# Key running sum on split float32r operands, with the V projection moved to another PSUM bank

A Trainium2 kernel in raw Bass, reviewed for correctness before it was run.

## The reference

~~~python
import numpy as np
import jax
import jax.numpy as jnp
def _softmax(x, axis=-1):
    return jax.nn.softmax(x, axis=axis)
def _gelu(x):
    return jax.nn.gelu(x, approximate=True)
def _silu(x):
    return jax.nn.silu(x)
def _sigmoid(x):
    return jax.nn.sigmoid(x)
def _layernorm(x, axis=-1, eps=1e-05):
    m = jnp.mean(x, axis=axis, keepdims=True)
    v = jnp.var(x, axis=axis, keepdims=True)
    return (x - m) / jnp.sqrt(v + eps)
def _scatter_add(tgt, idx, src, axis=0):
    return tgt.at[idx].add(src)
def _segment_sum(src, seg, n):
    return jax.ops.segment_sum(src, seg, n)
kernel_name = 'mk_seq_postln_d1_jaxref_r4_9938ad'
def setup_inputs(seed: int=0):
    np.random.seed(seed)
    _w = jnp.asarray
    def _L0_attn_setup():
        import jax, jax.numpy as jnp
        import numpy as np
        DIM = 256
        HEADS = 16
        HEAD_DIM = DIM // HEADS
        SCALE = float(HEAD_DIM ** (-0.25))
        ROPE_BASE = 10000.0
        def apply_rope(x):
            B, N, H, D = x.shape
            half = D // 2
            inv_freq = 1.0 / ROPE_BASE ** (jnp.arange(half, dtype=jnp.float32) / half)
            freqs = jnp.arange(N, dtype=jnp.float32)[:, None] * inv_freq[None, :]
            cos = jnp.cos(freqs)[None, :, None, :].astype(x.dtype)
            sin = jnp.sin(freqs)[None, :, None, :].astype(x.dtype)
            x1, x2 = (x[..., :half], x[..., half:])
            return jnp.concatenate([x1 * cos - x2 * sin, x1 * sin + x2 * cos], axis=-1)
        key = jax.random.key(seed)
        k1, k2, k3 = jax.random.split(key, 3)
        x = jax.random.normal(k1, (4, 1024, DIM), dtype=jnp.float32)
        w_qkv = jax.random.normal(k2, (DIM, 3 * DIM), dtype=jnp.float32) * 0.02
        w_out = jax.random.normal(k3, (DIM, DIM), dtype=jnp.float32) * 0.02
        return {'x': x, 'w_qkv': w_qkv, 'w_out': w_out}
    _L0_attn_in = _L0_attn_setup()
    def _L0_ffn_setup():
        import jax, jax.numpy as jnp
        import numpy as np
        TOP_K = 32
        TEMPERATURE = 1.0
        PARAM_SCALE = 0.02
        def _compose_weight(logits, A, B):
            vals, idx = jax.lax.top_k(logits, TOP_K)
            w = jax.nn.softmax(vals / TEMPERATURE)
            A_sel = A[idx]
            B_sel = B[idx]
            return jnp.einsum('k,kir,kro->io', w, A_sel, B_sel)
        key = jax.random.key(seed)
        ks = jax.random.split(key, 7)
        B, S, D, F, P, R = (2, 256, 256, 1024, 64, 64)
        x = jax.random.normal(ks[0], (B, S, D), dtype=jnp.float32)
        fc1_A = jax.random.normal(ks[1], (P, D, R), dtype=jnp.float32) * PARAM_SCALE
        fc1_B = jax.random.normal(ks[2], (P, R, F), dtype=jnp.float32) * PARAM_SCALE
        fc2_A = jax.random.normal(ks[3], (P, F, R), dtype=jnp.float32) * PARAM_SCALE
        fc2_B = jax.random.normal(ks[4], (P, R, D), dtype=jnp.float32) * PARAM_SCALE
        fc1_logits = jax.random.normal(ks[5], (P,), dtype=jnp.float32)
        fc2_logits = jax.random.normal(ks[6], (P,), dtype=jnp.float32)
        return {'x': x, 'fc1_A': fc1_A, 'fc1_B': fc1_B, 'fc2_A': fc2_A, 'fc2_B': fc2_B, 'fc1_logits': fc1_logits, 'fc2_logits': fc2_logits}
    _L0_ffn_in = _L0_ffn_setup()
    _d = {'L0_attn_x': _L0_attn_in['x'], 'L0_attn_w_qkv': _L0_attn_in['w_qkv'], 'L0_attn_w_out': _L0_attn_in['w_out'], 'L0_ffn_fc1_A': _L0_ffn_in['fc1_A'], 'L0_ffn_fc1_B': _L0_ffn_in['fc1_B'], 'L0_ffn_fc2_A': _L0_ffn_in['fc2_A'], 'L0_ffn_fc2_B': _L0_ffn_in['fc2_B'], 'L0_ffn_fc1_logits': _L0_ffn_in['fc1_logits'], 'L0_ffn_fc2_logits': _L0_ffn_in['fc2_logits']}
    _x0 = _d['L0_attn_x']
    _d['L0_attn_x'] = jax.random.normal(jax.random.fold_in(jax.random.key(seed), 1), (8, 1024, 256), dtype=_x0.dtype)
    del _x0
    return _d
def reference(L0_attn_x, L0_attn_w_qkv, L0_attn_w_out, L0_ffn_fc1_A, L0_ffn_fc1_B, L0_ffn_fc2_A, L0_ffn_fc2_B, L0_ffn_fc1_logits, L0_ffn_fc2_logits):
    def _L0_attn_ref(x, w_qkv, w_out):
        import jax, jax.numpy as jnp
        import numpy as np
        DIM = 256
        HEADS = 16
        HEAD_DIM = DIM // HEADS
        SCALE = float(HEAD_DIM ** (-0.25))
        ROPE_BASE = 10000.0
        def apply_rope(x):
            B, N, H, D = x.shape
            half = D // 2
            inv_freq = 1.0 / ROPE_BASE ** (jnp.arange(half, dtype=jnp.float32) / half)
            freqs = jnp.arange(N, dtype=jnp.float32)[:, None] * inv_freq[None, :]
            cos = jnp.cos(freqs)[None, :, None, :].astype(x.dtype)
            sin = jnp.sin(freqs)[None, :, None, :].astype(x.dtype)
            x1, x2 = (x[..., :half], x[..., half:])
            return jnp.concatenate([x1 * cos - x2 * sin, x1 * sin + x2 * cos], axis=-1)
        B, N, D = x.shape
        qkv = x @ w_qkv
        q, k, v = jnp.split(qkv, 3, axis=-1)
        q = q.reshape(B, N, HEADS, HEAD_DIM)
        k = k.reshape(B, N, HEADS, HEAD_DIM)
        v = v.reshape(B, N, HEADS, HEAD_DIM)
        q = apply_rope(q)
        k = apply_rope(k)
        q = jax.nn.elu(q * SCALE) + 1.0
        k = jax.nn.elu(k * SCALE) + 1.0
        qT = jnp.moveaxis(q, 1, 0)
        kT = jnp.moveaxis(k, 1, 0)
        vT = jnp.moveaxis(v, 1, 0)
        kv0 = jnp.zeros((B, HEADS, HEAD_DIM, HEAD_DIM), dtype=q.dtype)
        ks0 = jnp.zeros((B, HEADS, HEAD_DIM), dtype=q.dtype)
        def step(carry, qkv_t):
            kv, ks = carry
            qt, kt, vt = qkv_t
            kv = kv + jnp.einsum('bhd,bhm->bhdm', kt, vt)
            ks = ks + kt
            denom = jnp.maximum(jnp.einsum('bhd,bhd->bh', qt, ks), 1e-06)
            out_t = jnp.einsum('bhd,bhdm->bhm', qt, kv) / denom[..., None]
            return ((kv, ks), out_t)
        _, outT = jax.lax.scan(step, (kv0, ks0), (qT, kT, vT))
        out = jnp.moveaxis(outT, 0, 1).reshape(B, N, D)
        return out @ w_out
    def _L0_ffn_ref(x, fc1_A, fc1_B, fc2_A, fc2_B, fc1_logits, fc2_logits):
        import jax, jax.numpy as jnp
        import numpy as np
        TOP_K = 32
        TEMPERATURE = 1.0
        PARAM_SCALE = 0.02
        def _compose_weight(logits, A, B):
            vals, idx = jax.lax.top_k(logits, TOP_K)
            w = jax.nn.softmax(vals / TEMPERATURE)
            A_sel = A[idx]
            B_sel = B[idx]
            return jnp.einsum('k,kir,kro->io', w, A_sel, B_sel)
        W1 = _compose_weight(fc1_logits, fc1_A, fc1_B)
        W2 = _compose_weight(fc2_logits, fc2_A, fc2_B)
        h = jax.nn.gelu(jnp.einsum('bsd,df->bsf', x, W1))
        return jnp.einsum('bsf,fd->bsd', h, W2)
    x = L0_attn_x
    x = _layernorm(x + _L0_attn_ref(x, L0_attn_w_qkv, L0_attn_w_out), axis=-1)
    x = _layernorm(x + _L0_ffn_ref(x, L0_ffn_fc1_A, L0_ffn_fc1_B, L0_ffn_fc2_A, L0_ffn_fc2_B, L0_ffn_fc1_logits, L0_ffn_fc2_logits), axis=-1)
    return x
_drawn_inputs = setup_inputs
def setup_inputs(seed=0):
    import zlib
    import numpy as np
    out = dict(_drawn_inputs(seed))
    spreads = {}
    factors = {'L0_attn_w_qkv': 6.397,
     'L0_attn_w_out': 6.432,
     'L0_ffn_fc1_A': 8.0,
     'L0_ffn_fc1_B': 8.0,
     'L0_ffn_fc2_A': 8.0,
     'L0_ffn_fc2_B': 8.0,
     'L0_ffn_fc1_logits': 8.0,
     'L0_ffn_fc2_logits': 8.0}
    for name, (base, spread) in spreads.items():
        noise = np.random.default_rng([zlib.crc32(name.encode()), seed]).standard_normal(out[name].shape)
        drawn = base * np.exp(spread * noise) if base else spread * noise
        out[name] = jnp.asarray(drawn.astype(out[name].dtype))
    for name, factor in factors.items():
        out[name] = (out[name] * factor).astype(out[name].dtype)
    return out
~~~

## The kernel before

This version passed the check below.

Parts that the change does not touch are left out, as marked.

~~~python
from contextlib import ExitStack
import concourse.bass as bass
from concourse import mybir
F32 = mybir.dt.float32
F32R = mybir.dt.float32r
U32 = mybir.dt.uint32
ALU = mybir.AluOpType
ACT = mybir.ActivationFunctionType
AX = mybir.AxisListType
P = 128
BATCH, SEQ, DIM = 8, 1024, 256
HEADS, HD = 16, 16
HALF = 64
TILES = BATCH * SEQ // P
TILES_PER_SEQ = SEQ // P
KT = DIM // P
FFN = 1024
PRIMS, TOPK, RANK = 64, 32, 64
PAIRS = TOPK // 2
SLOTS = 4
ROUNDS = PAIRS // SLOTS
GROUP = 4
GROUPS = TILES // GROUP
FB = FFN // P
RING = 4
SPLITS = 2
LN_EPS = 1e-5
DEN_MIN = 1e-6
NEG = -3.0e38
CONSTS = dict(tri=P, tri_rest=P, score_mask=HALF, head_mask=P, ident=P, even=1, odd=1)
# ... lines 31 to 36 left out
def build_program(nc, xT, x, w_qkv, w_out, consts, rope_table, logits, factors, out):
    with ExitStack() as ctx:
        def sb(name, shape, dt=F32):
            return ctx.enter_context(nc.sbuf_tensor(name, shape, dt))
        def sem(name):
            return ctx.enter_context(nc.semaphore(name))
        psum = ctx.enter_context(nc.psum_tensor("psum", [P, 8, 512], F32))
        bank = [psum[:, i, :] for i in range(8)]
        stream = sb("stream", [P, TILES, DIM])
        cols, ncols = const_columns()
        const_sb = sb("const_sb", [P, ncols])
        def const(name):
            return const_sb[:, cols[name][0]:cols[name][1]]
        wqkv_hl = sb("wqkv_hl", [P, 2, KT, 3 * DIM], F32R)
        wout_hl = sb("wout_hl", [P, 2, KT, DIM], F32R)
# ... lines 52 to 59 left out
        top_scaled = sb("top_scaled", [2, TOPK])
        factor_w = sb("factor_w", [P, 2, PAIRS])
        xT_in = sb("xT_in", [P, 2, DIM])
        rope_tab = sb("rope_tab", [P, TILES_PER_SEQ, 2 * HD])
        scratch = sb("scratch", [P, 5, 2 * DIM])
        rope_cos, rope_sin, roped, feat_exp, feat_relu = (scratch[:, i] for i in range(5))
        feat = sb("feat", [P, 2, 2 * DIM])
        v_pad = sb("v_pad", [P, 2, HEADS, 2 * HD])
        den_prod = sb("den_prod", [P, DIM])
        den = sb("den", [P, HEADS])
        den_max = sb("den_max", [P, HEADS])
        den_inv = sb("den_inv", [P, HEADS])
        q_norm = sb("q_norm", [P, DIM])
        qT = sb("qT", [P, KT, P])
        qT_heads = sb("qT_heads", [P, KT, 2, P])
        kT = sb("kT", [P, KT, P])
        state_sb = sb("state_sb", [P, 2, KT, P])
        scores_sb = sb("scores_sb", [P, 4, 4, HALF])
        oT = sb("oT", [P, KT, P])
        fence_out = sb("fence_out", [P, 1])
        stats1 = sb("stats1", [P, TILES, 6])
        mean1 = sb("mean1", [P, TILES])
        moment_sum, moment_dif, moment_m2, moment_var, moment_sq = (
# ... lines 83 to 99 left out
        x1_group = scratch[:, 2:4].rearrange("p a b -> p (a b)").rearrange("p (t d) -> p t d", t=GROUP)
        x1T_hl = wqkv_hl[:].rearrange("p a k n -> p (a k n)")[:, 0:2 * KT * GROUP * P]\
            .rearrange("p (a k n) -> p a k n", a=2, k=KT)
        stats2 = sb("stats2", [P, GROUP, 6])
        mean2 = sb("mean2", [P, GROUP])
        var2 = sb("var2", [P, GROUP])
        rstd2 = sb("rstd2", [P, GROUP])
        b_qk, b_y, b_acc, b_o = bank[0:4]
        b_ksum, b_state = b_acc[:, 0:DIM], b_acc[:, DIM:2 * DIM]
        b_v = b_o[:, DIM:2 * DIM]
        b_scores = psum[:, 4:8, :]
        b_kT, b_qT = bank[6][:, 0:DIM], bank[7][:, 0:DIM]
        def flat(a):
            return a.rearrange("p a d -> p (a d)")
        s_logits, s_const, s_rope, s_wout = (sem(n) for n in (
            "logits_loaded", "const_loaded", "rope_loaded", "wout_loaded"))
        s_wqkv = [sem(f"wqkv_loaded{k}") for k in range(KT)]
        s_xin = [sem("xin_loaded0"), sem("xin_loaded1")]
        s_res = [sem("residual_loaded0"), sem("residual_loaded1")]
        s_slot = [sem(f"slot_loaded{s}") for s in range(SLOTS)]
        (topk_step, topk_done, top_exp_done, top_w_done, bcast_ready, factor_w_ready, zeroed, w_high, w_low) = (
            sem(n) for n in ("topk_step", "topk_done", "top_exp_done", "top_w_done", "bcast_ready",
                             "factor_w_ready", "zeroed", "w_high", "w_low"))
        (x_high, x_low, qk_ready, v_ready, qk_used, v_used, roped_ready, exp_done, relu_done, feat_ready,
         carry_ready, ksum_ready, ksum_used, den_done, den_max_done, den_inv_done, qnorm_ready,
         state_ready, mid_ready, own_done, kT_psum, qT_psum, kT_ready, qT_ready, scores_ready,
         scores_masked, o_ready, o_high, o_used, o_low, y_ready, y_used, stats1_ready) = (sem(n) for n in (
             "x_high", "x_low", "qk_ready", "v_ready", "qk_used", "v_used", "roped_ready", "exp_done", "relu_done",
             "feat_ready", "carry_ready", "ksum_ready", "ksum_used", "den_done", "den_max_done", "den_inv_done",
             "qnorm_ready", "state_ready", "mid_ready", "own_done", "kT_psum", "qT_psum",
             "kT_ready", "qT_ready", "scores_ready", "scores_masked", "o_ready", "o_high", "o_used", "o_low",
             "y_ready", "y_used", "stats1_ready"))
        (factor_high, factor_low, pair_summed, moment_step, w1_high, w1_low, w2_high, w2_low, var1_ready,
         rstd1_ready) = (sem(n) for n in (
             "factor_high", "factor_low", "pair_summed", "moment_step", "w1_high", "w1_low",
             "w2_high", "w2_low", "var1_ready", "rstd1_ready"))
        (x1_ready, x1_copied, x1T_psum, x1T_high, x1T_low, h_psum, h_act, h_low, y2_psum, y2_added,
# ... lines 137 to 141 left out
        def tile_loop(engine, step):
# ... lines 143 to 146 left out
            for t in range(TILES - 3, TILES):
                step(t, t % 2, t // 2 + 1)
        def at(t, least):
            return t >= least if isinstance(t, int) else least <= 1
        def before(t, end):
            return t < end if isinstance(t, int) else True
        def group_loop(engine, step):
            step(0, True, True)
            with engine.Fori(1, GROUPS - 2) as g:
                step(g, True, True)
# ... lines 157 to 161 left out
        def _(sp):
# ... lines 163 to 169 left out
            for k in range(KT):
                sp.dma_start(raw_qkv[:, k * 3 * DIM:(k + 1) * 3 * DIM], qkv_rows[:, k, :]).then_inc(s_wqkv[k], 16)
                load_tile(k, k)
            sp.dma_start(const_sb[:], consts).then_inc(s_const, 16)
            sp.dma_start(rope_tab[:], rope_table).then_inc(s_rope, 16)
            sp.dma_start(raw_out.rearrange("p (k n) -> p k n", k=KT), w_out.rearrange("(k p) n -> p k n", p=P))\
                .then_inc(s_wout, 16)
            def gather(fc, n, s, first):
                if not first:
                    sp.wait_ge(factor_low, fc * PAIRS + n - SLOTS + 1)
                for half in range(2):
                    k = sp.value_load(top_idx[fc:fc + 1, bass.ds(2 * n + half, 1)], min_val=0, max_val=PRIMS - 1)
                    sp.dma_start(slot[half * RANK:(half + 1) * RANK, s, :],
                                 factors[fc][bass.ds(k, 1)].rearrange("a r c -> (a r) c")).then_inc(s_slot[s], 16)
            def next_tile(t, p):
                sp.wait_ge(x_low, t - 1)
                load_tile(t, p)
            next_tile(2, 0)
# ... lines 188 to 206 left out
            with sp.Fori(1, ROUNDS) as r:
                for s in range(SLOTS):
                    gather(1, r * SLOTS + s, s, False)
            result_out = out.rearrange("(g t p) d -> g p t d", t=GROUP, p=P)
            def group_step(g, has_next, has_third):
# ... lines 212 to 217 left out
            sp.wait_ge(stored, 16 * GROUPS)
        @block.gpsimd
        def _(pool):
            def rope_sum(n):
                pool.wait_ge(qk_used, n + 1)
                if at(n, 1):
                    pool.wait_ge(relu_done, n)
                nc.gpsimd.tensor_tensor(roped, rope_cos, rope_sin, ALU.add).then_inc(roped_ready, 1)
            def split_x(n, p):
                pool.wait_ge(x_high, n + 1)
                nc.gpsimd.tensor_tensor(xT_low[:, p], xT_in[:, p], xT_high[:, p].bitcast(F32),
                                        ALU.subtract).then_inc(x_low, 1)
            def split_o(n):
                pool.wait_ge(o_used, n + 1)
                if at(n, 1):
                    pool.wait_ge(y_ready, n)
                nc.gpsimd.tensor_tensor(oT_low, oT[:], oT_high.bitcast(F32), ALU.subtract).then_inc(o_low, 1)
            def step(t, parity, number):
                if before(t, TILES - 1):
                    rope_sum(t + 1)
                if at(t, 1):
                    split_o(t - 1)
                if before(t, TILES - 3):
                    split_x(t + 3, 1 - parity)
            nc.gpsimd.memset(v_pad[:], 0.0).then_inc(zeroed, 1)
            nc.gpsimd.memset(exponent[:], -0.5).then_inc(zeroed, 1)
            split_x(0, 0)
            split_x(1, 1)
            rope_sum(0)
            split_x(2, 0)
            tile_loop(pool, step)
            split_o(TILES - 1)
            pool.wait_ge(var1_ready, 1)
            pool.wait_ge(zeroed, 2)
            nc.gpsimd.tensor_tensor(rstd1[:], var1[:], exponent[:], ALU.pow).then_inc(rstd1_ready, 1)
            with pool.Fori(0, GROUPS) as g:
                pool.wait_ge(var2_ready, g + 1)
                nc.gpsimd.tensor_tensor(rstd2[:], var2[:], exponent[:, 0:GROUP], ALU.pow).then_inc(rstd2_ready, 1)
        @block.scalar
        def _(act):
            copy = nc.scalar.activation
            def split_x(n, p, loads):
                act.wait_ge(s_xin[p], 16 * loads)
                if not (isinstance(n, int) and n < 2):
                    act.wait_ge(v_ready, n - 1)
                copy(xT_high[:, p], xT_in[:, p], ACT.Copy).then_inc(x_high, 1)
            def move_v(n, p):
                act.wait_ge(v_ready, n + 1)
                if isinstance(n, int) and n < 2:
                    act.wait_ge(zeroed, 2)
                dst = v_pad[:, p].rearrange("k (a b) c -> k a (b c)", b=2)
                dst = dst.rearrange("k a (b c) -> k a b c", c=HD)[:, :, 0:4:3, :]
                copy(dst, b_v.rearrange("k (a b c) -> k a b c", b=2, c=HD), ACT.Copy).then_inc(v_used, 1)
            def features(n):
                act.wait_ge(roped_ready, n + 1)
                if at(n, 1):
                    act.wait_ge(feat_ready, n)
                copy(feat_exp, roped, ACT.Exp).then_inc(exp_done, 1)
                copy(feat_relu, roped, ACT.Relu).then_inc(relu_done, 1)
            def move_o(n):
                act.wait_ge(o_ready, n + 1)
                if at(n, 1):
                    act.wait_ge(y_ready, n)
                o = b_o[:, 0:DIM].rearrange("p (k n) -> p k n", k=KT)
                copy(oT_high, o, ACT.Copy).then_inc(o_high, 1)
                copy(oT[:], o, ACT.Copy).then_inc(o_used, 1)
            def step(t, parity, number):
                act.wait_ge(kT_psum, t + 1)
                copy(kT[:], b_kT.rearrange("p (k n) -> p k n", k=KT), ACT.Copy).then_inc(kT_ready, 1)
                if at(t, 1):
                    move_o(t - 1)
                if before(t, TILES - 1):
                    features(t + 1)
                    move_v(t + 1, 1 - parity)
                act.wait_ge(qT_psum, t + 1)
                q = b_qT.rearrange("p (k n) -> p k n", k=KT)
                copy(qT_heads[:, :, 0, :], q, ACT.Copy, scale=const("even")).then_inc(qT_ready, 1)
                copy(qT_heads[:, :, 1, :], q, ACT.Copy, scale=const("odd")).then_inc(qT_ready, 1)
                copy(qT[:], q, ACT.Copy).then_inc(qT_ready, 1)
                if before(t, TILES - 3):
                    split_x(t + 3, 1 - parity, number + 2 if parity == 1 else number + 1)
            split_x(0, 0, 1)
            for k in range(KT):
                act.wait_ge(s_wqkv[k], 16)
                copy(wqkv_hl[:, 0, k, :], raw_qkv[:, k * 3 * DIM:(k + 1) * 3 * DIM], ACT.Copy).then_inc(w_high, 1)
            split_x(1, 1, 1)
            act.wait_ge(s_wout, 16)
            copy(wout_hl[:, 0].rearrange("p k n -> p (k n)"), raw_out, ACT.Copy).then_inc(w_high, 1)
            act.wait_ge(s_const, 16)
            act.wait_ge(topk_done, 1)
            nc.scalar.activation(top_exp[:], top_val[:], ACT.Exp, bias=neg_max[:, 0:1],
                                 accum_out=top_sum[:]).then_inc(top_exp_done, 1)
            features(0)
            move_v(0, 0)
            split_x(2, 0, 2)
            tile_loop(act, step)
            def move_x1T(g, first_bank):
                for k in range(KT):
                    act.wait_ge(x1T_psum, 2 * g + k + 1)
                    copy(x1T_hl[:, 0, k, :], bank[first_bank + k], ACT.Copy).then_inc(x1T_high, 1)
            def split_factors(fc, n, s):
                act.wait_ge(s_slot[s], 32 * (fc * ROUNDS + n + 1))
                pair = fc * PAIRS + n * SLOTS + s
                if not (isinstance(n, int) and fc == 0 and n == 0 and s < SPLITS):
                    act.wait_ge(pair_summed, pair - SPLITS + 1)
                copy(factor_hl[:, 0, s % SPLITS, DIM:], slot[:, s, DIM:], ACT.Copy)
                copy(factor_hl[:, 0, s % SPLITS, 0:DIM], slot[:, s, 0:DIM], ACT.Copy,
                     scale=factor_w[:, fc, bass.ds(n * SLOTS + s, 1)]).then_inc(factor_high, 1)
            act.wait_ge(factor_w_ready, 1)
            for s in range(SLOTS):
                split_factors(0, 0, s)
                if s == SPLITS - 1:
                    move_o(TILES - 1)
            with act.Fori(1, ROUNDS) as n:
                for s in range(SLOTS):
                    split_factors(0, n, s)
            for s in range(SLOTS):
                split_factors(1, 0, s)
                if s == 0:
                    act.wait_ge(pair_summed, PAIRS)
                copy(w1_hl[:, 0, s // 2, s % 2 * 512:(s % 2 + 1) * 512], bank[s], ACT.Copy).then_inc(w1_high, 1)
            move_x1T(0, 0)
            with act.Fori(1, ROUNDS) as n:
                for s in range(SLOTS):
                    split_factors(1, n, s)
            act.wait_ge(pair_summed, 2 * PAIRS)
            for k in range(2):
                copy(w2_hl[:, 0, 4 * k:4 * k + 4, :].rearrange("p (c f) n -> p c (f n)", c=2),
                     psum[:, 4 + 2 * k:6 + 2 * k, :], ACT.Copy).then_inc(w2_high, 1)
            def group_step(g, has_next, has_third):
                for f in range(FB):
                    act.wait_ge(h_psum, g * FB + f + 1)
                    if f == 0 and starts_late(g):
                        act.wait_ge(y2_psum, g * GROUP)
                    copy(hT_hl[:, 0, f, :], bank[f % RING], ACT.Gelu_apprx_tanh)
                    if f >= 2 or starts_late(g):
                        act.wait_ge(h_low, g * FB + f - 1)
                    copy(gelu_out[:, f % 2], bank[f % RING], ACT.Gelu_apprx_tanh).then_inc(h_act, 1)
                if has_next:
                    move_x1T(g + 1, 4)
            group_loop(act, group_step)
        @block.vector
        def _(dve):
# ... lines 361 to 378 left out
            for k in range(KT):
                dve.wait_ge(w_high, k + 1)
                nc.vector.tensor_tensor(wqkv_hl[:, 1, k, :], raw_qkv[:, k * 3 * DIM:(k + 1) * 3 * DIM],
                                        wqkv_hl[:, 0, k, :].bitcast(F32), ALU.subtract).then_inc(w_low, 1)
            dve.wait_ge(s_rope, 16)
            dve.wait_ge(s_const, 16)
            def rope(n):
                dve.wait_ge(qk_ready, n + 1)
                if at(n, 1):
                    dve.wait_ge(roped_ready, n)
                qk = b_qk.rearrange("p (h c) -> p h c", c=HD)
                position = n % TILES_PER_SEQ
# ... lines 391 to 393 left out
                for i, (a, b) in enumerate(((0, half), (half, 0))):
                    sin = rope_tab[:, bass.ds(position, 1), HD + a:HD + a + half].broadcast_to([P, 2 * HEADS, half])
                    last = nc.vector.tensor_tensor(rope_sin.rearrange("p (h c) -> p h c", c=HD)[:, :, a:a + half],
                                                   qk[:, :, b:b + half], sin, ALU.mult)
                last.then_inc(qk_used, 1)
            def finish_features(n, p):
                dve.wait_ge(exp_done, n + 1)
                dve.wait_ge(relu_done, n + 1)
                nc.vector.scalar_tensor_tensor(out=feat[:, p, :], in0=feat_exp, scalar=1.0, in1=feat_relu,
                                               op0=ALU.min, op1=ALU.add).then_inc(feat_ready, 1)
            def mask_state(which):
                return nc.vector.tensor_tensor(
                    state_sb[:, which], b_state.rearrange("p (k n) -> p k n", k=KT),
# ... lines 407 to 435 left out
            def layer_norm1(n, p, loads):
                dve.wait_ge(s_res[p], 16 * loads)
                dve.wait_ge(y_ready, n + 1)
                row = flat(stream[:, bass.ds(n, 1), :])
                nc.vector.tensor_tensor(row, b_y[:, 0:DIM], row, ALU.add).then_inc(y_used, 1)
                fence(y_used, n + 1)
                nc.vector.bn_stats(flat(stats1[:, bass.ds(n, 1), :]), row).then_inc(stats1_ready, 1)
            def step(t, parity, number):
                if isinstance(t, int):
                    carry(t, True if t == 0 else None)
                else:
                    carry(t, number - 1 if parity == 0 else None)
                dve.wait_ge(ksum_ready, t + 1)
                nc.vector.tensor_tensor(den_prod[:], feat[:, parity, 0:DIM], b_ksum, ALU.mult).then_inc(ksum_used, 1)
                dve.wait_ge(ksum_used, t + 1)
                nc.vector.tensor_reduce(den[:], den_prod[:].rearrange("p (h c) -> p h c", c=HD), AX.X, ALU.add)\
# ... lines 452 to 460 left out
                if before(t, TILES - 1):
                    finish_features(t + 1, 1 - parity)
                if at(t, 1):
                    layer_norm1(t - 1, 1 - parity, number if parity == 1 else number - 1)
                dve.wait_ge(state_ready, 2 * t + 1)
                mask_state(1).then_inc(mid_ready, 1)
                for part in range(2):
                    dve.wait_ge(scores_ready, 2 * t + part + 1)
                    tiles = slice(2 * part, 2 * part + 2)
                    nc.vector.tensor_tensor(
                        scores_sb[:, tiles], b_scores[:, tiles, 0:4 * HALF].rearrange("p r (h q) -> p r h q", h=4),
                        const("score_mask").unsqueeze(1).unsqueeze(1).broadcast_to([P, 2, 4, HALF]),
                        ALU.mult).then_inc(scores_masked, 1)
                if before(t, TILES - 2):
                    rope(t + 2)
            rope(0)
            dve.wait_ge(w_high, KT + 1)
            nc.vector.tensor_tensor(wout_hl[:, 1].rearrange("p k n -> p (k n)"), raw_out,
                                    wout_hl[:, 0].rearrange("p k n -> p (k n)").bitcast(F32), ALU.subtract).then_inc(w_low, 1)
            dve.wait_ge(top_exp_done, 1)
            chained(nc.vector.reciprocal(top_inv[:], top_sum[:]))
            chained(nc.vector.tensor_scalar(top_scaled[:], top_exp[:], top_inv[:, 0:1], None, ALU.mult))
            for fc in range(2):
                last = nc.vector.tensor_scalar(top_w[:, fc, :], top_scaled[:], const("ident")[0:2, fc:fc + 1], None, ALU.mult)
            last.then_inc(top_w_done, 1)
            finish_features(0, 0)
            dve.wait_ge(bcast_ready, 1)
            nc.vector.tensor_copy(factor_w[:], b_y[:, DIM:DIM + 2 * PAIRS].rearrange("p (f n) -> p f n", f=2))\
                .then_inc(factor_w_ready, 1)
            rope(1)
            tile_loop(dve, step)
            def split_factors(fc, n, s):
                pair = fc * PAIRS + n * SLOTS + s
                dve.wait_ge(s_slot[s], 32 * (fc * ROUNDS + n + 1))
                dve.wait_ge(factor_high, pair + 1)
                high, low = factor_hl[:, 0, s % SPLITS], factor_hl[:, 1, s % SPLITS]
                nc.vector.tensor_tensor(low[:, DIM:], slot[:, s, DIM:], high[:, DIM:].bitcast(F32), ALU.subtract)
                nc.vector.scalar_tensor_tensor(out=low[:, 0:DIM], in0=slot[:, s, 0:DIM],
                                               scalar=factor_w[:, fc, bass.ds(n * SLOTS + s, 1)],
                                               in1=high[:, 0:DIM].bitcast(F32), op0=ALU.mult,
                                               op1=ALU.subtract).then_inc(factor_low, 1)
            def normalise1(g):
                for j in range(GROUP):
                    t = g * GROUP + j
                    row = flat(stream[:, bass.ds(t, 1), :])
                    nc.vector.tensor_scalar(row, row, mean1[:, bass.ds(t, 1)],
                                            rstd1[:, bass.ds(t, 1)], ALU.subtract, ALU.mult).then_inc(x1_ready, 1)
            def split_x1T(g, first_bank):
                for k in range(KT):
                    dve.wait_ge(x1T_high, 2 * g + k + 1)
                    nc.vector.tensor_tensor(x1T_hl[:, 1, k, :], bank[first_bank + k], x1T_hl[:, 0, k, :].bitcast(F32),
                                            ALU.subtract).then_inc(x1T_low, 1)
            for s in range(SLOTS):
                split_factors(0, 0, s)
# ... lines 515 to 521 left out
            for s in range(SLOTS):
# ... lines 523 to 525 left out
                nc.vector.tensor_tensor(w1_hl[:, 1, s // 2, part], bank[s], w1_hl[:, 0, s // 2, part].bitcast(F32),
                                        ALU.subtract).then_inc(w1_low, 1)
                if s == 0:
                    dve.wait_ge(rstd1_ready, 1)
# ... lines 530 to 534 left out
            for k in range(2):
                dve.wait_ge(w2_high, k + 1)
                high, low = (w2_hl[:, i, 4 * k:4 * k + 4, :].rearrange("p (c f) n -> p c (f n)", c=2) for i in range(2))
                nc.vector.tensor_tensor(low, psum[:, 4 + 2 * k:6 + 2 * k, :], high.bitcast(F32),
                                        ALU.subtract).then_inc(w2_low, 1)
            def finish_group(g):
                dve.wait_ge(rstd2_ready, g + 1)
# ... lines 542 to 545 left out
            def group_step(g, has_next, has_third):
                for f in range(FB):
# ... lines 548 to 550 left out
                    nc.vector.tensor_tensor(hT_hl[:, 1, f, :], gelu_out[:, f % 2], hT_hl[:, 0, f, :].bitcast(F32),
                                            ALU.subtract).then_inc(h_low, 1)
                if has_next:
                    split_x1T(g + 1, 4)
# ... lines 555 to 570 left out
        def _(pe):
            mm = nc.tensor.matmul
            def split_product(to, left, right, start=True, first=True, last=True):
                terms = ((0, 0), (0, 1), (1, 0))
                for i, (a, b) in enumerate(terms):
                    product = mm(to, left[a], right[b], start=start and first and i == 0,
                                 stop=(last and i == 2) or not start, skip_group_check=not start)
                return product
            def project_qk(n, p, ks=range(KT)):
                pe.wait_ge(x_high, n + 1)
                pe.wait_ge(x_low, n + 1)
                if at(n, 1):
                    pe.wait_ge(qk_used, n)
                for k in ks:
                    last = split_product(b_qk, (xT_high[:, p, k * P:(k + 1) * P], xT_low[:, p, k * P:(k + 1) * P]),
                                         (wqkv_hl[:, 0, k, 0:2 * DIM], wqkv_hl[:, 1, k, 0:2 * DIM]),
                                         first=(k == 0), last=(k == KT - 1))
                if k == KT - 1:
                    last.then_inc(qk_ready, 1)
            def project_v(n, p):
                if at(n, 1):
                    pe.wait_ge(v_used, n)
                    if not (isinstance(n, int) and n == 1):
                        pe.wait_ge(o_used, n - 1)
                for k in range(KT):
                    last = split_product(b_v, (xT_high[:, p, k * P:(k + 1) * P], xT_low[:, p, k * P:(k + 1) * P]),
                                         (wqkv_hl[:, 0, k, 2 * DIM:], wqkv_hl[:, 1, k, 2 * DIM:]),
                                         first=(k == 0), last=(k == KT - 1))
                last.then_inc(v_ready, 1)
            def output_projection(t):
                pe.wait_ge(o_high, t + 1)
                pe.wait_ge(o_low, t + 1)
                if at(t, 1):
                    pe.wait_ge(y_used, t)
                for k in range(KT):
                    last = split_product(b_y[:, 0:DIM], (oT_high[:, k, :], oT_low[:, k, :]),
                                         (wout_hl[:, 0, k, :], wout_hl[:, 1, k, :]), first=(k == 0), last=(k == KT - 1))
                last.then_inc(y_ready, 1)
            def add_to_state(half, parity):
                rows = slice(half * HALF, (half + 1) * HALF)
                values = v_pad[rows, parity].rearrange("k (a b) c -> k a (b c)", b=2)
                values = values.rearrange("k a (b c) -> k a b c", c=HD)[:, :, 0:4:3, :]
                for k in range(KT):
                    last = mm(b_state[:, k * P:(k + 1) * P], feat[rows, parity, DIM + k * P:DIM + (k + 1) * P],
                              values[:, 4 * k:4 * k + 4], start=False, stop=True, skip_group_check=True)
                last.then_inc(state_ready, 1)
            def transpose(to, src, before_last=None):
                for k in range(KT):
                    if k == KT - 1 and before_last is not None:
                        before_last()
                    last = nc.tensor.transpose(to[:, k * P:(k + 1) * P], src[:, k * P:(k + 1) * P], const("ident"))
                return last
            def transpose_k(n, p, before_last=None):
                pe.wait_ge(feat_ready, n + 1)
                transpose(b_kT, feat[:, p, DIM:2 * DIM], before_last).then_inc(kT_psum, 1)
            def step(t, parity, number):
                pe.wait_ge(feat_ready, t + 1)
                pe.wait_ge(carry_ready, t + 1)
                mm(b_ksum, const("tri"), feat[:, parity, DIM:2 * DIM], start=False, stop=True,
                   skip_group_check=True).then_inc(ksum_ready, 1)
                if before(t, TILES - 1):
                    project_v(t + 1, 1 - parity)
                pe.wait_ge(ksum_used, t + 1)
                pe.wait_ge(v_used, t + 1)
                add_to_state(0, parity)
                if at(t, 1):
                    output_projection(t - 1)
                pe.wait_ge(qnorm_ready, t + 1)
                transpose(b_qT, q_norm).then_inc(qT_psum, 1)
                if before(t, TILES - 2):
                    project_qk(t + 2, parity)
                pe.wait_ge(kT_ready, t + 1)
                pe.wait_ge(qT_ready, 3 * t + 3)
                for part in range(2):
                    for k in range(KT):
                        for half in range(2):
                            span = slice(half * HALF, (half + 1) * HALF)
                            for r in (2 * part, 2 * part + 1):
                                rows = slice(32 * r, 32 * r + 32)
                                last = mm(b_scores[span, r, k * P:(k + 1) * P], kT[rows, k, span],
                                          qT_heads[rows, k, :, span], start=True, stop=True)
                    last.then_inc(scores_ready, 1)
                pe.wait_ge(mid_ready, t + 1)
                mm(b_ksum, const("tri_rest"), feat[:, parity, DIM:2 * DIM], start=False, stop=True,
                   skip_group_check=True)
                add_to_state(1, parity)
                if before(t, TILES - 1):
                    pe.wait_ge(v_used, t + 2)
                elif at(t, 1):
                    pe.wait_ge(o_used, t)
                for k in range(KT):
                    for half in range(2):
                        if half == 1:
                            pe.wait_ge(scores_masked, 2 * t + k + 1)
                        mm(b_o[:, k * P + half * HALF:k * P + (half + 1) * HALF], state_sb[:, half, k, :],
                           qT[:, k, half * HALF:(half + 1) * HALF], start=(half == 0 and k == 0), stop=False,
                           skip_group_check=True)
                def own_keys(half):
                    span = slice(half * HALF, (half + 1) * HALF)
                    for h in range(4):
                        for r in range(4):
                            column = h // 2 * P + half * HALF
                            last = mm(b_o[32 * r:32 * r + 32, column:column + HALF],
                                      v_pad[span, parity, h // 2 * 8 + 2 * r + h % 2, :], scores_sb[span, r, h, :],
                                      start=False, stop=True, skip_group_check=True)
                    return last
                own_keys(0).then_inc(own_done, 1)
                if before(t, TILES - 1):
                    transpose_k(t + 1, 1 - parity, lambda: pe.wait_ge(own_done, t + 1))
                else:
                    pe.wait_ge(own_done, t + 1)
                own_keys(1).then_inc(o_ready, 1)
            pe.wait_ge(w_high, KT)
            pe.wait_ge(w_low, KT)
            project_qk(0, 0)
            project_v(0, 0)
            pe.wait_ge(s_const, 16)
            pe.wait_ge(top_w_done, 1)
            for fc in range(2):
                for half in range(2):
                    last = mm(b_y[half * RANK:(half + 1) * RANK, DIM + fc * PAIRS:DIM + (fc + 1) * PAIRS],
                              const("tri")[0:2, RANK:2 * RANK], top_w[:, fc, half:TOPK:2], start=True, stop=True)
            last.then_inc(bcast_ready, 1)
            project_qk(1, 1)
            pe.wait_ge(factor_w_ready, 1)
            pe.wait_ge(w_low, KT + 1)
            transpose_k(0, 0)
            tile_loop(pe, step)
            output_projection(TILES - 1)
            def add_pair(fc, n, s, first):
                pe.wait_ge(factor_low, fc * PAIRS + n * SLOTS + s + 1)
                part = [factor_hl[:, i, s % SPLITS] for i in range(2)]
                if fc == 0:
                    products = [(bank[2 * m + c], slice(m * P, (m + 1) * P), slice(DIM + c * 512, DIM + (c + 1) * 512),
                                 first) for m in range(KT) for c in range(2)]
                else:
                    products = [(bank[4 + f // 2][:, (f % 2) * DIM:(f % 2 + 1) * DIM],
                                 slice(DIM + f * P, DIM + (f + 1) * P), slice(0, DIM), first and f % 2 == 0)
                                for f in range(FB)]
                for to, left, right, start in products:
                    for i, (a, b) in enumerate(((0, 0), (0, 1), (1, 0))):
                        last = mm(to, part[a][:, left], part[b][:, right], start=start and i == 0, stop=True,
                                  skip_group_check=True)
                last.then_inc(pair_summed, 1)
            def transpose_x1(g, first_bank):
                pe.wait_ge(x1_copied, 16 * (g + 1))
                for k in range(KT):
# ... lines 718 to 720 left out
                    last.then_inc(x1T_psum, 1)
            pe.wait_ge(qk_used, TILES)
            pe.wait_ge(o_used, TILES)
            for s in range(SLOTS):
                if s == 0:
# ... lines 726 to 783 left out
def kernel(L0_attn_x, L0_attn_w_qkv, L0_attn_w_out, L0_ffn_fc1_A, L0_ffn_fc1_B, L0_ffn_fc2_A, L0_ffn_fc2_B,
# ... lines 785 to 805 left out
    ap = {n: nc.dram_tensor(n, a.shape, mybir.dt.from_np(a.dtype), kind="ExternalInput").ap() for n, a in arrays.items()}
    out = nc.dram_tensor("out", (TILES * P, DIM), F32, kind="ExternalOutput").ap()
# ... lines 808 to 812 left out
~~~

## The change

The two fp32 triangular matmuls that build the running key sum become pairs of float32r matmuls. ScalarE rounds the key features into `k_hl[:, 0]`, GpSimd writes the remainder into `k_hl[:, 1]`, and `tri_r` holds both triangular constants in float32r. The V projection moves from the attention-output bank to the upper half of the output-projection bank, so `project_v` no longer waits for the previous tile's output to be evacuated. V can then be copied out before the next features are computed, and the one-off factor-weight broadcast moves to `b_o`.

~~~diff
--- before.py
+++ after.py
@@ -69,8 +69,10 @@
         den = sb("den", [P, HEADS])
         den_max = sb("den_max", [P, HEADS])
         den_inv = sb("den_inv", [P, HEADS])
         q_norm = sb("q_norm", [P, DIM])
+        tri_r = sb("tri_r", [P, 2, P], F32R)
+        k_hl = sb("k_hl", [P, 2, DIM], F32R)
         qT = sb("qT", [P, KT, P])
         qT_heads = sb("qT_heads", [P, KT, 2, P])
         kT = sb("kT", [P, KT, P])
         state_sb = sb("state_sb", [P, 2, KT, P])
@@ -105,9 +107,9 @@
         var2 = sb("var2", [P, GROUP])
         rstd2 = sb("rstd2", [P, GROUP])
         b_qk, b_y, b_acc, b_o = bank[0:4]
         b_ksum, b_state = b_acc[:, 0:DIM], b_acc[:, DIM:2 * DIM]
-        b_v = b_o[:, DIM:2 * DIM]
+        b_v = b_y[:, DIM:2 * DIM]
         b_scores = psum[:, 4:8, :]
         b_kT, b_qT = bank[6][:, 0:DIM], bank[7][:, 0:DIM]
         def flat(a):
             return a.rearrange("p a d -> p (a d)")
@@ -119,13 +121,13 @@
         s_slot = [sem(f"slot_loaded{s}") for s in range(SLOTS)]
         (topk_step, topk_done, top_exp_done, top_w_done, bcast_ready, factor_w_ready, zeroed, w_high, w_low) = (
             sem(n) for n in ("topk_step", "topk_done", "top_exp_done", "top_w_done", "bcast_ready",
                              "factor_w_ready", "zeroed", "w_high", "w_low"))
-        (x_high, x_low, qk_ready, v_ready, qk_used, v_used, roped_ready, exp_done, relu_done, feat_ready,
+        (k_high, k_low, x_high, x_low, qk_ready, v_ready, qk_used, v_used, roped_ready, exp_done, relu_done, feat_ready,
          carry_ready, ksum_ready, ksum_used, den_done, den_max_done, den_inv_done, qnorm_ready,
          state_ready, mid_ready, own_done, kT_psum, qT_psum, kT_ready, qT_ready, scores_ready,
          scores_masked, o_ready, o_high, o_used, o_low, y_ready, y_used, stats1_ready) = (sem(n) for n in (
-             "x_high", "x_low", "qk_ready", "v_ready", "qk_used", "v_used", "roped_ready", "exp_done", "relu_done",
+             "k_high", "k_low", "x_high", "x_low", "qk_ready", "v_ready", "qk_used", "v_used", "roped_ready", "exp_done", "relu_done",
              "feat_ready", "carry_ready", "ksum_ready", "ksum_used", "den_done", "den_max_done", "den_inv_done",
              "qnorm_ready", "state_ready", "mid_ready", "own_done", "kT_psum", "qT_psum",
              "kT_ready", "qT_ready", "scores_ready", "scores_masked", "o_ready", "o_high", "o_used", "o_low",
              "y_ready", "y_used", "stats1_ready"))
@@ -226,8 +228,12 @@
             def split_x(n, p):
                 pool.wait_ge(x_high, n + 1)
                 nc.gpsimd.tensor_tensor(xT_low[:, p], xT_in[:, p], xT_high[:, p].bitcast(F32),
                                         ALU.subtract).then_inc(x_low, 1)
+            def split_k(n, p):
+                pool.wait_ge(k_high, n + 1)
+                nc.gpsimd.tensor_tensor(k_hl[:, 1], feat[:, p, DIM:2 * DIM], k_hl[:, 0].bitcast(F32),
+                                        ALU.subtract).then_inc(k_low, 1)
             def split_o(n):
                 pool.wait_ge(o_used, n + 1)
                 if at(n, 1):
                     pool.wait_ge(y_ready, n)
@@ -236,16 +242,19 @@
                 if before(t, TILES - 1):
                     rope_sum(t + 1)
                 if at(t, 1):
                     split_o(t - 1)
+                if before(t, TILES - 1):
+                    split_k(t + 1, 1 - parity)
                 if before(t, TILES - 3):
                     split_x(t + 3, 1 - parity)
             nc.gpsimd.memset(v_pad[:], 0.0).then_inc(zeroed, 1)
             nc.gpsimd.memset(exponent[:], -0.5).then_inc(zeroed, 1)
             split_x(0, 0)
             split_x(1, 1)
             rope_sum(0)
             split_x(2, 0)
+            split_k(0, 0)
             tile_loop(pool, step)
             split_o(TILES - 1)
             pool.wait_ge(var1_ready, 1)
             pool.wait_ge(zeroed, 2)
@@ -267,8 +276,13 @@
                     act.wait_ge(zeroed, 2)
                 dst = v_pad[:, p].rearrange("k (a b) c -> k a (b c)", b=2)
                 dst = dst.rearrange("k a (b c) -> k a b c", c=HD)[:, :, 0:4:3, :]
                 copy(dst, b_v.rearrange("k (a b c) -> k a b c", b=2, c=HD), ACT.Copy).then_inc(v_used, 1)
+            def split_k(n, p):
+                act.wait_ge(feat_ready, n + 1)
+                if at(n, 1):
+                    act.wait_ge(state_ready, 2 * n)
+                copy(k_hl[:, 0], feat[:, p, DIM:2 * DIM], ACT.Copy).then_inc(k_high, 1)
             def features(n):
                 act.wait_ge(roped_ready, n + 1)
                 if at(n, 1):
                     act.wait_ge(feat_ready, n)
@@ -286,15 +300,17 @@
                 copy(kT[:], b_kT.rearrange("p (k n) -> p k n", k=KT), ACT.Copy).then_inc(kT_ready, 1)
                 if at(t, 1):
                     move_o(t - 1)
                 if before(t, TILES - 1):
+                    move_v(t + 1, 1 - parity)
                     features(t + 1)
-                    move_v(t + 1, 1 - parity)
                 act.wait_ge(qT_psum, t + 1)
                 q = b_qT.rearrange("p (k n) -> p k n", k=KT)
                 copy(qT_heads[:, :, 0, :], q, ACT.Copy, scale=const("even")).then_inc(qT_ready, 1)
                 copy(qT_heads[:, :, 1, :], q, ACT.Copy, scale=const("odd")).then_inc(qT_ready, 1)
                 copy(qT[:], q, ACT.Copy).then_inc(qT_ready, 1)
+                if before(t, TILES - 1):
+                    split_k(t + 1, 1 - parity)
                 if before(t, TILES - 3):
                     split_x(t + 3, 1 - parity, number + 2 if parity == 1 else number + 1)
             split_x(0, 0, 1)
             for k in range(KT):
@@ -306,11 +322,13 @@
             act.wait_ge(s_const, 16)
             act.wait_ge(topk_done, 1)
             nc.scalar.activation(top_exp[:], top_val[:], ACT.Exp, bias=neg_max[:, 0:1],
                                  accum_out=top_sum[:]).then_inc(top_exp_done, 1)
+            copy(tri_r[:].rearrange("p a n -> p (a n)"), const_sb[:, 0:2 * P], ACT.Copy)
+            move_v(0, 0)
             features(0)
-            move_v(0, 0)
             split_x(2, 0, 2)
+            split_k(0, 0)
             tile_loop(act, step)
             def move_x1T(g, first_bank):
                 for k in range(KT):
                     act.wait_ge(x1T_psum, 2 * g + k + 1)
@@ -484,9 +502,9 @@
                 last = nc.vector.tensor_scalar(top_w[:, fc, :], top_scaled[:], const("ident")[0:2, fc:fc + 1], None, ALU.mult)
             last.then_inc(top_w_done, 1)
             finish_features(0, 0)
             dve.wait_ge(bcast_ready, 1)
-            nc.vector.tensor_copy(factor_w[:], b_y[:, DIM:DIM + 2 * PAIRS].rearrange("p (f n) -> p f n", f=2))\
+            nc.vector.tensor_copy(factor_w[:], b_o[:, 0:2 * PAIRS].rearrange("p (f n) -> p f n", f=2))\
                 .then_inc(factor_w_ready, 1)
             rope(1)
             tile_loop(dve, step)
             def split_factors(fc, n, s):
@@ -589,10 +607,8 @@
                     last.then_inc(qk_ready, 1)
             def project_v(n, p):
                 if at(n, 1):
                     pe.wait_ge(v_used, n)
-                    if not (isinstance(n, int) and n == 1):
-                        pe.wait_ge(o_used, n - 1)
                 for k in range(KT):
                     last = split_product(b_v, (xT_high[:, p, k * P:(k + 1) * P], xT_low[:, p, k * P:(k + 1) * P]),
                                          (wqkv_hl[:, 0, k, 2 * DIM:], wqkv_hl[:, 1, k, 2 * DIM:]),
                                          first=(k == 0), last=(k == KT - 1))
@@ -619,22 +635,27 @@
                     if k == KT - 1 and before_last is not None:
                         before_last()
                     last = nc.tensor.transpose(to[:, k * P:(k + 1) * P], src[:, k * P:(k + 1) * P], const("ident"))
                 return last
+            def add_keys(which):
+                for i in range(2):
+                    last = mm(b_ksum, tri_r[:, which], k_hl[:, i], start=False, stop=True, skip_group_check=True)
+                return last
             def transpose_k(n, p, before_last=None):
                 pe.wait_ge(feat_ready, n + 1)
                 transpose(b_kT, feat[:, p, DIM:2 * DIM], before_last).then_inc(kT_psum, 1)
             def step(t, parity, number):
-                pe.wait_ge(feat_ready, t + 1)
+                pe.wait_ge(k_low, t + 1)
                 pe.wait_ge(carry_ready, t + 1)
-                mm(b_ksum, const("tri"), feat[:, parity, DIM:2 * DIM], start=False, stop=True,
-                   skip_group_check=True).then_inc(ksum_ready, 1)
+                add_keys(0).then_inc(ksum_ready, 1)
                 if before(t, TILES - 1):
                     project_v(t + 1, 1 - parity)
                 pe.wait_ge(ksum_used, t + 1)
                 pe.wait_ge(v_used, t + 1)
                 add_to_state(0, parity)
                 if at(t, 1):
+                    if before(t, TILES - 1):
+                        pe.wait_ge(v_used, t + 2)
                     output_projection(t - 1)
                 pe.wait_ge(qnorm_ready, t + 1)
                 transpose(b_qT, q_norm).then_inc(qT_psum, 1)
                 if before(t, TILES - 2):
@@ -650,14 +671,11 @@
                                 last = mm(b_scores[span, r, k * P:(k + 1) * P], kT[rows, k, span],
                                           qT_heads[rows, k, :, span], start=True, stop=True)
                     last.then_inc(scores_ready, 1)
                 pe.wait_ge(mid_ready, t + 1)
-                mm(b_ksum, const("tri_rest"), feat[:, parity, DIM:2 * DIM], start=False, stop=True,
-                   skip_group_check=True)
+                add_keys(1)
                 add_to_state(1, parity)
-                if before(t, TILES - 1):
-                    pe.wait_ge(v_used, t + 2)
-                elif at(t, 1):
+                if at(t, 1):
                     pe.wait_ge(o_used, t)
                 for k in range(KT):
                     for half in range(2):
                         if half == 1:
@@ -687,9 +705,9 @@
             pe.wait_ge(s_const, 16)
             pe.wait_ge(top_w_done, 1)
             for fc in range(2):
                 for half in range(2):
-                    last = mm(b_y[half * RANK:(half + 1) * RANK, DIM + fc * PAIRS:DIM + (fc + 1) * PAIRS],
+                    last = mm(b_o[half * RANK:(half + 1) * RANK, fc * PAIRS:(fc + 1) * PAIRS],
                               const("tri")[0:2, RANK:2 * RANK], top_w[:, fc, half:TOPK:2], start=True, stop=True)
             last.then_inc(bcast_ready, 1)
             project_qk(1, 1)
             pe.wait_ge(factor_w_ready, 1)
~~~

## The check

The check is the build for the chip, then a run in the instruction-level simulator with its race detector on. The run must end, and the outputs must be finite and agree with the reference within bounds. The ways it can end:

A. it passes
B. a data race: two accesses to the same memory (SBUF, PSUM or DRAM) that nothing orders, a PSUM bank conflict among them
C. a semaphore race: a wait that different increments can meet, or an increment or clear that is not ordered with a wait and can change what the wait sees
D. deadlock or hang: instructions wait on each other for ever, whether the build finds the cycle, the simulator stops, or the run times out
E. NaN or inf turns up in an output or on the way
F. wrong values: finite, but they differ from the reference by more than the check allows
G. a read of memory that was never written or still holds another tile's data, or an access out of bounds
H. the build refuses the kernel: no space, an operand or instruction that the hardware rules do not allow, or a check of the builder such as low-precision accumulation
I. the chip stops the program with an error

## The review, before the run

**Bank 1, now `b_y` in columns 0:256 and `b_v` in 256:512 (least trusted).** PE writes both halves, ACT reads `b_v`, and DVE reads `b_y`. Both groups open with a start flag. The Trainium skill's PSUM page says that clears the written-bits of the whole bank, and that two engines on one bank and quadrant collide even when both read. So every pair needs an order.
- `project_v(t+1)` against the DVE read in `layer_norm1(t-2)`: there is no direct wait on `y_used`. PE step t first waits `carry_ready, t + 1`. DVE raises that in `carry(t)`, after step t-1 ran `layer_norm1(t-2)` and its `fence(y_used, n + 1)`. Ordered.
- `project_v(t+1)` against the ACT read of V(t): `pe.wait_ge(v_used, n)` with n = t+1. Ordered.
- `output_projection(t-1)` against ACT reading V(t+1): the new `pe.wait_ge(v_used, t + 2)`. At t = 63 that wait is skipped, but `pe.wait_ge(v_used, t + 1)` already asked for 64, the last value. At t = 0 there is no output projection, and `project_v(2)` waits for 2.
- `move_v(t+1)` against DVE reads: `layer_norm1(t-2)` is before `project_v(t+1)`, and `layer_norm1(t-1)` follows `output_projection(t-1)`, which follows `v_used`. No read overlaps.
- Each group's six matmuls are contiguous in PE order, so neither start flag cuts the other's partial sum.

**Bank 3.** The broadcast into `b_o[..., fc*16:(fc+1)*16]` is read by DVE after `bcast_ready`. PE waits `factor_w_ready` before step 0. In later steps `pe.wait_ge(o_used, t)` covers `move_o(t-1)`. V no longer lives here, so dropping `o_used` from `project_v` is sound.

**`k_hl`, single-buffered.** ACT overwrites half 0 for tile n after `state_ready, 2 * n`. That is raised by `add_to_state(1)` of tile n-1, which PE issues after `add_keys(1)`; matmuls complete in program order (the Trainium skill's TensorE page). GpSimd overwrites half 1 after `k_high, n + 1`, so it inherits that order. Each of `k_high` and `k_low` has one producer and reaches 1 + 63 = 64, and PE waits for at most 64.

**`feat`.** It has two new readers. `finish_features(t+1)` overwrites tile t-1's half after DVE waited `ksum_ready, t + 1`. PE reached that increment only after `k_low` for t-1, hence after both `split_k(t-1)` reads. Replacing PE's `feat_ready` wait by `k_low` keeps the order transitively.

**`tri_r`.** ACT writes it after `s_const` and before its own `split_k(0)`. PE first reads it after `k_low` 1. It copies columns 0:256, which are `tri` and `tri_rest` if `const_columns` follows the order of `CONSTS`.

**`v_pad`.** `move_v(t+1)` now precedes `features`, but still follows `move_o(t-1)` and its `o_ready, t` wait. That covers tile t-1's `own_keys` reads.

**Deadlock.** ACT in step t runs kT, `move_o(t-1)`, `move_v(t+1)`, `features(t+1)`, qT copies, `split_k(t+1)`, `split_x(t+3)`. `v_ready` t+2 needs only `k_low` t+1, `carry_ready` t+1 and `v_used` t+1, all from earlier work or the head of DVE's step. `state_ready` 2t+2 needs `mid_ready`, which needs `features(t+1)` and `layer_norm1(t-1)`, both ahead of ACT's wait. The later `x_low` hurts only if the hidden SP order loads residual m after x tile m+6, which two x buffers make implausible. The prologue closes too: `split_k(0)` needs `feat_ready` 1, and `kT_psum` 1 does not depend on ACT's loop.

**Numerics and legality.** 0/1 constants are exact in float32r, and high plus low recovers nearly the whole fp32 key. All four matmuls into `b_ksum` keep `start=False`, so they accumulate on the same state as before. Dtypes and bitcasts follow `xT_high`/`xT_low`. The new tensors cost 1 KiB and 2 KiB per partition; a rough sum with the evident aliasing leaves room, though some allocations are hidden.

Chances: A 86%, B 4%, C 1%, D 3%, E 1%, F 2%, G 1%, H 2%, I 0%.
Forecast: A

## The result

The version passed the check.

## Which parts matter

Each of these was run through the same check:

- the change without its part at lines 637 to 691 (from `output_projection(t - 1)`) of the kernel before: failed with a data race ("PsumBankConflict: PSUM bank conflict (core 0): PE WRITE(psum) and the earlier Activation READ(psum) both use PSUM bank 1, partitions 0-31, and nothing orders them: the earlier instruction is Activation instruction #8 and engine PE is only synchronized with Activation instructions through #6. Two engines may not access one 2048-byte PSUM bank within the same 32-partition quadrant at the same time, reads included and whether or not their bytes overlap (here partitions 0-127 on Activation and 0-63 on PE): the bank is one single-ported RAM per partition and ")

## Why

The riskiest place is bank 1. It now holds the output projection in columns 0:256 and V in columns 256:512, written by PE and read by DVE and ACT. The Trainium skill's PSUM page says two engines may not use one bank and quadrant at the same time, reads included, so disjoint columns are not enough.

**The factor-weight broadcast.** This is what the run with a part left out decides. Without the part at lines 637 to 691, the tool reports PE writing partitions 0-63 of bank 1 against an earlier ACT read of the bank.
- Up to the end of the tile loop, every ACT read of bank 1 is a `move_v`. `project_v` and `output_projection` write 128 partitions, so the 64-partition writer is the broadcast, back in `b_y`.
- Counting ACT's activations from one gives `split_x(0)`, two `w_high` copies, `split_x(1)`, the `w_out` copy, the top-k exponential (#6), the `tri_r` copy (#7), `move_v(0, 0)` (#8).
- PE had waited on `top_w_done`, which follows `top_exp_done`. That reaches #6 and not #8, as the message says.

With `b_o[half * RANK:(half + 1) * RANK, fc * PAIRS:(fc + 1) * PAIRS]` the broadcast lies in bank 3. Its only reader there is the DVE copy, after `bcast_ready`. PE waits `factor_w_ready` before step 0, and ACT first touches bank 3 in `move_o(0)`, after `o_ready`. V's move into bank 1 is what put the broadcast in conflict there.

**V against the output projection in the loop.** ACT runs `move_o(t - 1)` and then `move_v(t + 1, ...)`. The `o_high` and `o_low` waits in `output_projection(t - 1)` therefore do not cover the V copy; the new `pe.wait_ge(v_used, t + 2)` does. In the last step `pe.wait_ge(v_used, t + 1)` already asks for 64. Left at its old place after `add_to_state(1, parity)`, the wait would come too late for this bank. By reading, that would be a second conflict of the same kind. Not run alone: the left-out part spans this edit too, and the reported conflict lies in the prologue.

**V against DVE's read of y.** `project_v(t + 1)` has no `y_used` wait. It follows `carry_ready, t + 1`, which DVE raises in step t (in `carry`, whose body is left out), after step t-1 fenced its `y_used` in `layer_norm1(t - 2)`. PE writes the next y only after V has been copied out. PE's `mid_ready` and `scores_masked` waits in step t-1 give the same order, since DVE raises both after `layer_norm1(t - 2)` in that step.

**`k_hl`, one buffer.** Both `add_keys` calls of a tile read it. ACT overwrites half 0 after `act.wait_ge(state_ready, 2 * n)`, the increment after the second call of the previous tile. GpSimd writes half 1 after `k_high`, so it inherits that order. A wait on `ksum_ready` would free the buffer after the first call only. Not run.

**No cycle.** In ACT's step `move_o`, `move_v`, `features` and the qT copies all stand before `split_k(t + 1)`, which waits for `state_ready` 2t+2. That needs `mid_ready`, hence `finish_features(t + 1)` and `layer_norm1(t - 1)`, which need nothing from ACT or GpSimd beyond those earlier ACT copies and the GpSimd work before its own `split_k`. The residual load comes from SP, whose order is only partly printed.

**Numerics.** High plus low stands for the fp32 key, and the triangular constants are taken to be zeros and ones, their values not being printed. The pass shows the outputs stay within the bound, not by what margin.

The evidence does not settle which other edits in the left-out span would fail alone.

## On a chip

The pass covers the simulator's arithmetic and its race model; how closely two float32r matmuls on a high and a low part match the fp32 matmul on a chip, and whether the change saves time, remain open. For the float32r accuracy this rests on nothing shown, and the check timed nothing.

## The review in hindsight

The forecast was right. What decided it was taking bank 1 as a whole, "every pair needs an order", and giving each loop pair it listed an order. That includes `output_projection(t-1)` against ACT's read of V(t+1), closed by "the new `pe.wait_ge(v_used, t + 2)`". The bank 3 paragraph also closed the moved broadcast correctly.

There is one real gap. The review treats the broadcast only in its new home and never says why it left bank 1. In `b_y` it would meet `move_v(0, 0)`, because the latest ACT instruction that PE's waits reach at that point is, through `top_w_done`, the top-k exponential, and `move_v(0, 0)` stands after that in ACT's order. The run with the part left out reports a pair that the count above identifies as this one. The review's list of bank 1 pairs is all loop traffic, so the most instructive edit went unexplained, though its safety was shown.

## What to carry to other kernels

When a buffer moves to another PSUM bank, list every user of the new bank again, one-off prologue matmuls included, and ask what orders each pair of engines. Disjoint columns do not help: the tool's message states the rule for one bank and quadrant as "reads included and whether or not their bytes overlap". For each pair, find the last instruction of the other engine that the waits before the later access reach, and count whether the earlier access lies beyond it.
